# A change to a kernel

A Trainium2 kernel in raw Bass. Each change is traced through the code before it is run; then its result is given, and at the end why.

## The inputs

From the reference program:

~~~python
kernel_name = 'mk_gnn_preln_d1_gnn_r64_07be55'
~~~

The reference program's inputs, by name, type and shape:

~~~text
x: float32 [100000, 64]
src: int32 [50000]
dst: int32 [50000]
edge_attr_32: float32 [50000, 32]
L0_gnn_Wq: float32 [64, 128]
L0_gnn_bq: float32 [128]
L0_gnn_Wk: float32 [64, 128]
L0_gnn_bk: float32 [128]
L0_gnn_Wv: float32 [64, 128]
L0_gnn_bv: float32 [128]
L0_gnn_We: float32 [32, 128]
L0_gnn_Wp: float32 [128, 64]
L0_gnn_bp: float32 [64]
L0_gnn_ln1_g: float32 [64]
L0_gnn_ln1_b: float32 [64]
L0_gnn_ln2_g: float32 [64]
L0_gnn_ln2_b: float32 [64]
L0_gnn_W1: float32 [64, 64]
L0_gnn_b1: float32 [64]
L0_gnn_W2: float32 [64, 64]
L0_gnn_b2: float32 [64]
~~~

## The kernel

This version passes the check below. Parts that the changes do not touch are left out, as marked.

~~~python
import concourse.bass as bass
from concourse import mybir
from contextlib import ExitStack
def gnn_layer(nc, x, src, dst, eattr, Wq, bq, Wk, bk, Wv, bv, We, Wp, bp,
              g1, be1, g2, be2, W1, b1, W2, b2, ends, edge_rows, states, out):
    f32 = mybir.dt.float32
    i32 = mybir.dt.int32
    ALU = mybir.AluOpType
    ACT = mybir.ActivationFunctionType
    AX = mybir.AxisListType
    P = 128
    N, C = x.shape
    E, ED = eattr.shape
    H = 2
    HC = H * C
    NT, ET = 32, 8
    B = -(-E // (P * ET))
    EPP = B * ET
    PF = E // EPP
    EL = E - PF * EPP
    FULL_EA = EL // ET
    XT = 2 * ET
    ROWS = P * NT
    NB = -(-N // ROWS)
    LASTP = (N - (NB - 1) * ROWS) // NT
    NCH = NT // 8
    EPS = 1e-5
    FAR = float(2 ** 20)
    NEG = -1e30
    SW = HC + 2 * H
    assert NT == 2 * XT and PF == P - 1 and EL % ET == 0 and B % 2 == 1 and NB % 2 == 1
    assert (N - (NB - 1) * ROWS) % NT == 0
    KS = C + ED + 1
    KD = C + 1
    ctx = ExitStack()
    with ctx:
        def sb(name, shape, dt=f32):
            return ctx.enter_context(nc.sbuf_tensor(name, shape, dt))
        def pb(name, shape):
            return ctx.enter_context(nc.psum_tensor(name, shape, f32))
        def sem(name):
            return ctx.enter_context(nc.semaphore(name))
# ... lines 43 to 53 left out
        wq_s = sb("wq_s", [KD, HC])
        wkv_s = sb("wkv_s", [KS, 2, HC])
# ... lines 56 to 58 left out
        w1bd = sb("w1bd", [P, P])
# ... lines 60 to 81 left out
        DX = [sb(f"DX{i}", [P, NT, C]) for i in range(2)]
        DY = sb("DY", [P, NT, C])
        DO = [sb(f"DO{i}", [P, NT, C]) for i in range(2)]
        XO = [sb(f"XO{i}", [P, NT, C]) for i in range(2)]
        OUTS = sb("OUTS", [P, NCH, 8 * C])
# ... lines 87 to 97 left out
        G = [sb(f"G{i}", [P, XT, C]) for i in range(2)]
        X = [sb(f"X{i}", [P, XT, C]) for i in range(2)]
        XD = [sb(f"XD{i}", [P, ET, C]) for i in range(2)]
        Y = sb("Y", [P, XT, C])
        aug_s = [sb(f"aug_s{i}", [P, ET, KS]) for i in range(2)]
        aug_d = sb("aug_d", [P, ET, KD])
        HB = [sb(f"HB{i}", [P, ET, C]) for i in range(2)]
        OE = [sb(f"OE{i}", [P, ET, C]) for i in range(2)]
        OUTE = sb("OUTE", [P, 8 * C])
        rec = [sb(f"rec{i}", [P, ET, SW]) for i in range(2)]
# ... lines 108 to 114 left out
        OV = 2 * XT
        VN = OV + ET
# ... lines 117 to 119 left out
        srcT = DO[0][0:KS, 0:XT, :].rearrange("p (h t) c -> p h (t c)", h=2)
        dstT = DO[0][0:KD, XT:2 * XT, :].rearrange("p (h t) c -> p h (t c)", h=2)
        q_sb = DO[1][:, 0:XT, :].rearrange("p (h t) c -> p h (t c)", h=2)
        aggT = DO[1][:, XT:2 * XT, :].rearrange("p (h t) c -> p h (t c)", h=2)
        qk = DY[:, 0:XT, :].rearrange("p (t g) c -> p t (g c)", g=2)
        aggn = DY[:, XT:2 * XT, :].rearrange("p (t g) c -> p t (g c)", g=2)
# ... lines 126 to 130 left out
        rden = sb("rden", [P, 2, H, ET])
        z2e = sb("z2e", [P, 8 * C])
        z2eT = sb("z2eT", [P, 512])
# ... lines 134 to 152 left out
        tp = [pb(f"tp{i}", [P, 512]) for i in range(2)]
        k_ps = pb("k_ps", [P, 512])
        q_ps = pb("q_ps", [P, 512])
        v_ps = [pb(f"v_ps{i}", [P, 512]) for i in range(2)]
        hid_ps = pb("hid_ps", [P, 512])
# ... lines 158 to 192 left out
        eattr_in = [sem(f"eattr_in{i}") for i in range(2)]
        x_stats = sem("x_stats")
        x_sums = sem("x_sums")
        x_mean = sem("x_mean")
# ... lines 197 to 199 left out
        relued = sem("relued")
# ... lines 201 to 207 left out
        zsrc_ready = sem("zsrc_ready")
# ... lines 209 to 211 left out
        agg_T = sem("agg_T")
        src_ev, dst_ev = sem("src_ev"), sem("dst_ev")
        agg_ev = sem("agg_ev")
        q_mm, k_mm, v_mm = sem("q_mm"), sem("k_mm"), sem("v_mm")
        q_evac = sem("q_evac")
        qk_ready = sem("qk_ready")
# ... lines 218 to 225 left out
        rden_ready = sem("rden_ready")
        wv_ready = sem("wv_ready")
        chain = sem("chain")
        aggn_ready = sem("aggn_ready")
# ... lines 230 to 238 left out
        ze_ev = sem("ze_ev")
        hide_mm = sem("hide_mm")
# ... lines 241 to 265 left out
        f_out = sem("f_out")
        def wide(ap, n):
            return ap.unsqueeze(2).broadcast_to([ap.shape[0], ap.shape[1], n])
        def rows(ap, n):
            return ap.unsqueeze(1).broadcast_to([ap.shape[0], n, ap.shape[1]])
        def tiles(ap):
            return ap.rearrange("p (t c) -> p t c", c=C)
        def flat(ap):
            return ap.rearrange("p a t -> p (a t)")
        ea_main = eattr[0:PF * EPP, :].rearrange("(p t) c -> p t c", t=EPP)
        ea_last = eattr[PF * EPP:E, :].rearrange("(p t) c -> p t c", p=1)
        ECUT = PF // 16 * 16
        LCUT = LASTP // 16 * 16
        block = ctx.enter_context(nc.Block())
        @block.sync
        def _(sp):
            def load_nodes(d, par, tail=False, first=False):
                if not first:
                    sp.wait_ge(d_xused, d - 1)
                if tail:
                    xb = x[d * ROWS:N, :].rearrange("(p j) c -> p j c", j=NT)
                    sp.dma_start(DX[par][0:LCUT], xb[0:LCUT]).then_inc(d_in[par], 16)
                    sp.dma_start(DX[par][LCUT:LASTP], xb[LCUT:LASTP]).then_inc(d_in[par], 16)
                else:
                    xb = x[bass.ds(d * ROWS, ROWS), :].rearrange("(p j) c -> p j c", j=NT)
                    sp.dma_start(DX[par][0:P // 2], xb[0:P // 2]).then_inc(d_in[par], 16)
                    sp.dma_start(DX[par][P // 2:P], xb[P // 2:P]).then_inc(d_in[par], 16)
            def store_nodes(d, tail=False):
                for c in range(NCH):
                    sp.wait_ge(out_ready[c], d + 1)
                    t = slice(8 * c, 8 * c + 8)
                    if tail:
                        ob = out[d * ROWS:N, :].rearrange("(p j) c -> p j c", j=NT)[:, t]
                        sp.dma_start(ob[0:LCUT], tiles(OUTS[0:LCUT, c, :])).then_inc(stored[c], 16)
                        sp.dma_start(ob[LCUT:LASTP], tiles(OUTS[LCUT:LASTP, c, :]))\
                          .then_inc(stored[c], 16)
                    else:
                        ob = out[bass.ds(d * ROWS, ROWS), :].rearrange("(p j) c -> p j c", j=NT)
                        sp.dma_start(ob[:, t], tiles(OUTS[:, c, :])).then_inc(stored[c], 16)
            def load_edges(b, par, n, full=True, first=False):
                sp.wait_ge(ends_stored[par], 16 * n)
                if not first:
                    sp.wait_ge(relued, b - 1)
                sp.dma_start(X[par][:, :, :], ends[:, bass.ds(b * XT, XT), :])\
                  .then_inc(ends_in[par], 16)
                if not first:
                    sp.wait_ge(src_T, 2 * (b - 1))
                ea = aug_s[par][:, :, C:C + ED]
                sp.dma_start(ea[0:ECUT], ea_main[0:ECUT, bass.ds(b * ET, ET), :])\
                  .then_inc(eattr_in[par], 16)
                sp.dma_start(ea[ECUT:PF], ea_main[ECUT:PF, bass.ds(b * ET, ET), :])\
                  .then_inc(eattr_in[par], 16)
                sp.dma_start(ea[PF:P], ea_last[:, bass.ds(b * ET, ET) if full else slice(0, ET), :])\
                  .then_inc(eattr_in[par], 16)
            def load_targets(b, par, first=False):
                if not first:
                    sp.wait_ge(mlpe_mm, b - 1)
                sp.dma_start(XD[par][:, :, :], ends[:, bass.ds(b * XT + ET, ET), :])\
                  .then_inc(xd_in[par], 16)
            def store_targets(b):
                sp.wait_ge(oute_ready, b + 1)
                sp.dma_start(edge_rows[:, bass.ds(b * ET, ET), :], tiles(OUTE[:, :]))\
                  .then_inc(rows_stored, 16)
            def store_states(s, par):
                sp.wait_ge(chain, ET * (s + 1))
                sp.dma_start(states[:, bass.ds(s * ET, ET), :], rec[par][:, :, :])\
                  .then_inc(state_stored[par], 16)
# ... lines 333 to 383 left out
            store_nodes(NB - 1, tail=True)
            def step(s, par, n, load=True, targets=True, **kw):
                if load:
                    load_edges(s + 2, par, n + 1, **kw)
                load_targets(s, par, first=not targets)
                if targets:
                    store_targets(s - 2)
                store_states(s, par)
            step(0, 0, 1, targets=False)
            step(1, 1, 1, targets=False)
            SPLIT = (FULL_EA - 2) // 2
# ... lines 395 to 422 left out
            def tick(i, first=False):
                if not first:
                    pool.wait_ge(ticked, i)
                pool.tensor_tensor(ticks[:, 0:1], ticks[:, 1:2], ticks[:, 2:3], ALU.add)\
                    .then_inc(ticked, 1)
# ... lines 428 to 440 left out
            def keep_block(b, par, n, i):
                pool.wait_ge(gathered[par], 16 * XT * n)
                tick(i)
                pool.dma_start(ends[:, bass.ds(b * XT, XT), :], G[par][:, :, :])\
                    .then_inc(ends_stored[par], 16)
# ... lines 446 to 463 left out
            def fetch_rows(b, par, n, i, first=False):
                pool.wait_ge(rows_stored, 16 * (b + 1))
                if not first:
                    pool.wait_ge(scattered[par], 16 * ET * (n - 1))
                pool.tensor_copy(idx[par][:, 0:ET], scati[:, bass.ds(b * ET, ET)])\
                    .then_inc(idx_ready, 1)
                pool.wait_ge(idx_ready, B + b + 1)
                tick(i)
                pool.dma_start(G[par][:, 0:ET, :], edge_rows[:, bass.ds(b * ET, ET), :])\
                    .then_inc(rows_in[par], 16)
            def scatter_block(par, n, i):
                pool.wait_ge(rows_in[par], 16 * n)
                tick(i)
                for t in range(ET):
                    pool.indirect_dma_start(
                        out, bass.IndirectOffsetOnAxis(ap=idx[par][:, t:t + 1], axis=0),
                        G[par][:, t, :], None, bounds_check=last_row, oob_is_err=False)\
                        .then_inc(scattered[par], 16)
# ... lines 482 to 509 left out
        def _(pe):
            pe.wait_ge(consts_in, 16 * 21)
            pe.wait_ge(w_placed, 1)
            def fold(outp, m, i, n, edge):
                lc, lb, lo = pick[m]
                def r(t):
                    return flat(t[:, i:i + n, :])
                pe.matmul(outp, lc[:, :], r(gwqkv), start=True, stop=False)
                pe.matmul(outp, lb[:, :], r(wqkv), start=False, stop=False)
                if edge:
                    for a in range(n):
                        pe.matmul(outp[:, a * HC:(a + 1) * HC], place_edge[:, :], we[:, :],
                                  start=False, stop=False)
                pe.matmul(outp, lo[:, :], r(bqkv), start=False, stop=True)
# ... lines 524 to 529 left out
            def transposes(bank, m, srcs, done):
                for j, a in enumerate(srcs):
                    ins = pe.transpose(tp[bank][0:m, j * P:(j + 1) * P], a, ident[:, :])
                ins.then_inc(done, 1)
            def nodes_mlp(d, par, first=False):
                def turn(c):
                    pe.wait_ge(z2_ready[c], d + 1)
                    if c >= 2:
                        pe.wait_ge(z_ev[c - 2], d + 1)
                    elif not first:
                        pe.wait_ge(z_ev[c + 2], d)
                    transposes(c % 2, P, [z2[:, c, j * P:(j + 1) * P] for j in range(4)], z_T[c])
                def up(c):
                    pe.wait_ge(z_ev[c], d + 1)
                    if c >= 2:
                        pe.wait_ge(gelu_done[c - 2], d + 1)
                    pe.matmul(hid_b[c % 2][:, :], w1bd[:, :], z2T[:, c, :], start=True, stop=True)\
                      .then_inc(hid_mm[c], 1)
# ... lines 548 to 564 left out
                for c in range(NCH):
                    turn(c)
                    up(c)
                    if c:
                        down(c - 1)
                down(NCH - 1)
            nodes_mlp(0, 0, first=True)
            with pe.Fori(0, NB // 2) as k:
                nodes_mlp(2 * k + 1, 1)
                nodes_mlp(2 * k + 2, 0)
            for c in range(NCH):
                pe.wait_ge(out_ready[c], NB)
            def qkv(s, par, n, first=False):
                for h in range(2):
                    if h == 0:
                        pe.wait_ge(eattr_in[par], 48 * n)
                        pe.wait_ge(zsrc_ready, s + 1)
                        if not first:
                            pe.wait_ge(agg_ev, 2 * s)
                    else:
                        pe.wait_ge(src_ev, 2 * s + 1)
                    transposes(0, KS, [aug_s[par][:, 4 * h + j, :] for j in range(4)], src_T)
                    if h == 0:
                        pe.wait_ge(zdst_ready, s + 1)
                    else:
                        pe.wait_ge(dst_ev, 2 * s + 1)
                    transposes(1, KD, [aug_d[:, 4 * h + j, :] for j in range(4)], dst_T)
                    pe.wait_ge(src_ev, 2 * s + h + 1)
                    if not first:
                        pe.wait_ge(wv_ready, 2 * (s - 1) + h + 1)
                    for j in range(4):
                        ins = pe.matmul(v_ps[h][:, j * P:(j + 1) * P],
                                        srcT[:, h, j * P:(j + 1) * P],
                                        wkv_s[:, 1, :], start=True, stop=True)
                    ins.then_inc(v_mm, 1)
                    pe.wait_ge(dst_ev, 2 * s + h + 1)
                    if h or not first:
                        pe.wait_ge(q_evac, 2 * s + h)
                    for j in range(4):
                        ins = pe.matmul(q_ps[:, j * P:(j + 1) * P], dstT[:, h, j * P:(j + 1) * P],
                                        wq_s[:, :], start=True, stop=True)
                    ins.then_inc(q_mm, 1)
                    if h or not first:
                        pe.wait_ge(qk_ready, 2 * s + h)
                    for j in range(4):
                        ins = pe.matmul(k_ps[:, j * P:(j + 1) * P], srcT[:, h, j * P:(j + 1) * P],
                                        wkv_s[:, 0, :], start=True, stop=True)
                    ins.then_inc(k_mm, 1)
            def targets_mlp(s, par, n, qkv_done=True):
                if qkv_done:
                    pe.wait_ge(src_ev, 2 * s + 2)
                else:
                    pe.wait_ge(agg_ev, 2 * B)
                    pe.wait_ge(ze_ev, s - 2)
                pe.wait_ge(z2e_ready, s - 1)
                transposes(0, P, [z2e[:, j * P:(j + 1) * P] for j in range(4)], ze_T)
                pe.wait_ge(o_proj, s if qkv_done else B)
                if not qkv_done:
                    pe.wait_ge(oute_ready, s - 2)
                pe.wait_ge(xd_in[par], 16 * n)
                pe.matmul(res_ps[:, :], ones_row[:, :], flat(b2row[:, :, :]),
                          start=True, stop=False)
                pe.matmul(res_ps[:, :], ident[:, :], flat(XD[par][:, :, :]),
                          start=False, stop=False)
                pe.matmul(res_ps[:, :], ident[:, :], flat(OE[par][:, :, :]),
                          start=False, stop=False)
                pe.wait_ge(ze_ev, s - 1)
                pe.matmul(hid_ps[:, :], w1bd[:, :], z2eT[:, :], start=True, stop=True)\
                  .then_inc(hide_mm, 1)
                pe.wait_ge(gelue_done, s - 1)
                for j in range(4):
                    ins = pe.matmul(res_ps[:, j * P:(j + 1) * P], hide[:, j * P:(j + 1) * P],
                                    w2bd[:, :], start=False, stop=j == 3)
                ins.then_inc(mlpe_mm, 1)
            def project(s, mlp_before):
                pe.wait_ge(aggn_ready, s + 1)
                for h, bank in enumerate((1, 0)):
                    if mlp_before and bank == 0:
                        pe.wait_ge(ze_ev, s - 1)
                    transposes(bank, P, [aggn[:, 4 * h + j, :] for j in range(4)], agg_T)
                if mlp_before:
                    pe.wait_ge(oute_ready, s - 1)
                pe.matmul(res_ps[:, :], ones_row[:, :], flat(bprow[:, :, :]),
                          start=True, stop=False)
                for h in range(2):
                    pe.wait_ge(agg_ev, 2 * s + h + 1)
                    for j in range(4):
                        ins = pe.matmul(res_ps[:, (4 * h + j) * C:(4 * h + j + 1) * C],
                                        aggT[:, h, j * P:(j + 1) * P], wp[:, :],
                                        start=False, stop=h == 1 and j == 3)
                ins.then_inc(proj_mm, 1)
# ... lines 656 to 695 left out
        def _(act):
            def nodes_relu(d, par, c, early=False):
                if c % 2 == 0:
                    act.wait_ge(d_centered, 2 * d + c // 2 + 1)
                if c == 0:
                    act.wait_ge(d_rs, d + 1)
                    if not early:
                        act.wait_ge(d_xused, d - 1)
                for t in range(8 * c, 8 * c + 8):
                    ins = act.activation(DO[par][:, t, :], DY[:, t, :], ACT.Relu,
                                         scale=drs[:, t:t + 1])
                ins.then_inc(d_relued, 1)
            def nodes_step(d, par, relu=True, mlp=True, early=False):
                if relu:
                    act.wait_ge(d_xvar, d + 1)
                if mlp:
                    act.wait_ge(d_ovar, d)
                act.activation(dsd[:, :], dvars[:, :], ACT.Sqrt).then_inc(d_sd, 1)
                def turned(c):
                    act.wait_ge(z_T[c], d)
                    act.activation(z2T[:, c, :], tp[c % 2][:, :], ACT.Copy).then_inc(z_ev[c], 1)
                def out_chunk(c):
                    act.wait_ge(mlp_mm[c], d)
                    if not early:
                        act.wait_ge(stored[c], 16 * (d - 1))
                    act.activation(OUTS[:, c, :], res_b[c % 2][:, :], ACT.Copy)\
                       .then_inc(out_ready[c], 1)
                for c in range(NCH):
                    if relu:
                        nodes_relu(d, par, c, early)
                    if mlp and c == NCH // 2 - 1:
                        turned(0)
                if mlp:
                    for c in range(NCH):
                        if c:
                            turned(c)
                        if c >= 2:
                            out_chunk(c - 2)
                        act.wait_ge(hid_mm[c], d)
                        act.activation(hid[:, c, :], hid_b[c % 2][:, :], ACT.Gelu,
                                       bias=b1g[:, 0:1]).then_inc(gelu_done[c], 1)
                    out_chunk(NCH - 2)
                    out_chunk(NCH - 1)
            nodes_step(0, 0, mlp=False, early=True)
            nodes_step(1, 1, early=True)
            nodes_step(2, 0)
            with act.Fori(1, NB // 2) as k:
                nodes_step(2 * k + 1, 1)
                nodes_step(2 * k + 2, 0)
            nodes_step(NB, 1, relu=False)
            def evacuate_qkv(s):
                for h in range(2):
                    act.wait_ge(src_T, 2 * s + h + 1)
                    act.activation(srcT[:, h, :], tp[0][0:KS, :], ACT.Copy).then_inc(src_ev, 1)
                    act.wait_ge(dst_T, 2 * s + h + 1)
                    act.activation(dstT[:, h, :], tp[1][0:KD, :], ACT.Copy).then_inc(dst_ev, 1)
                    act.wait_ge(q_mm, 2 * s + h + 1)
                    act.activation(q_sb[:, h, :], q_ps[:, :], ACT.Copy).then_inc(q_evac, 1)
            def exps(s):
                act.wait_ge(ex_ready, s + 1)
                act.activation(cw[:, :, :, 1:ET + 1].rearrange("p a h t -> p (a h) t"),
                               ex[:, :, :, :].rearrange("p a h t -> p (a h) t"), ACT.Exp)\
                   .then_inc(cw_ready, 1)
            def relus(b, par):
                act.wait_ge(x_mean, b + 1)
                for t in range(XT):
                    ins = act.activation(Y[:, t, :], X[par][:, t, :], ACT.Relu,
                                         bias=nmean[:, t:t + 1])
                ins.then_inc(relued, 1)
            def turned(s):
                act.wait_ge(ze_T, s - 1)
                act.activation(z2eT[:, :], tp[0][:, :], ACT.Copy).then_inc(ze_ev, 1)
            def mlp(s, early=False):
                act.wait_ge(hide_mm, s - 1)
                act.activation(hide[:, :], hid_ps[:, :], ACT.Gelu, bias=b1g[:, 0:1])\
                   .then_inc(gelue_done, 1)
                act.wait_ge(mlpe_mm, s - 1)
                if not early:
                    act.wait_ge(rows_stored, 16 * (s - 2))
                act.activation(OUTE[:, :], res_ps[:, :], ACT.Copy).then_inc(oute_ready, 1)
            def roots(s, norms=True, targets=True):
                if norms:
                    act.wait_ge(y_var, s + 2)
                if targets:
                    act.wait_ge(o_var, s)
                act.activation(sd[:, :], vars_[:, :], ACT.Sqrt).then_inc(sd_ready, 1)
            def project(s):
                for h in range(2):
                    act.wait_ge(agg_T, 2 * s + h + 1)
                    act.activation(aggT[:, h, :], tp[1 - h][:, :], ACT.Copy).then_inc(agg_ev, 1)
            def step(s, par, with_mlp=True, early=False, norms=True, targets=True):
                evacuate_qkv(s)
                if with_mlp:
                    turned(s)
                if norms:
                    relus(s + 1, 1 - par)
                exps(s)
                if with_mlp:
                    mlp(s, early)
                roots(s, norms, targets)
                project(s)
            relus(0, 0)
            roots(-1, targets=False)
            step(0, 0, with_mlp=False, targets=False)
            step(1, 1, with_mlp=False)
            step(2, 0, early=True)
            step(3, 1)
            with act.Fori(2, B // 2) as k:
                step(2 * k, 0)
                step(2 * k + 1, 1)
            step(B - 1, 0, norms=False)
            turned(B)
# ... lines 808 to 817 left out
            act.wait_ge(f_zT, 1)
            act.activation(fzT[:, 0, :], v_ps[0][0:C, 0:P], ACT.Copy).then_inc(f_zev, 1)
            act.wait_ge(f_hid, 1)
            act.activation(fzT[:, 1, :], v_ps[1][0:C, P:2 * P], ACT.Gelu, bias=b1g[0:C, 0:1])\
               .then_inc(f_gelu, 1)
        @block.vector
        def _(dve):
            linked = [0]
            def link(ins):
                linked[0] += 1
                ins.then_inc(link_done, 1)
                dve.wait_ge(link_done, linked[0])
# ... lines 830 to 890 left out
            for h in range(2):
                a, z = h * C, (h + 1) * C
                dve.tensor_copy(w1bd[a:z, a:z], tp[0][a:z, 0:C])
            dve.tensor_tensor(b1g[:, :], b1col[:, :], hid_ps[:, 0:1], ALU.add).then_inc(w_ready, 1)
            def variances(st, w, sums, diff2, n, mean_to=None, mean_done=None, factor=0.5):
                dve.tensor_tensor(w[:, 1, :], st[:, :, 1], st[:, :, 4], ALU.subtract)
# ... lines 897 to 907 left out
            def nodes_statistics(d, par, n):
                dve.wait_ge(d_in[par], 32 * n)
                for t in range(NT):
                    ins = dve.bn_stats(dst_x[:, t, :], DX[par][:, t, :])
                ins.then_inc(d_xstats, 1)
            def nodes_bias(d, par):
                for c in range(NCH):
                    dve.wait_ge(d_relued, NCH * d + c + 1)
                    o = DO[par][:, 8 * c:8 * c + 8, :]
                    ins = dve.tensor_tensor(o, o, rows(bp_b[:, :], 8), ALU.add)
                ins.then_inc(d_biased, 1)
            def nodes_variances(d):
                dve.wait_ge(d_xstats, d + 1)
                variances(dst_x, dsm, d_xsums, d_xdiff2, d + 1, dmean[:, :], d_mean)\
                    .then_inc(d_xv64, 1)
                dve.wait_ge(d_xv64, d + 1)
                dve.tensor_scalar(dvars[:, 0:NT], dsm[:, 3, :], 1.0 / C, EPS, ALU.mult, ALU.add)\
                   .then_inc(d_xvar, 1)
            def nodes_second(d, par, early=False):
                dve.wait_ge(d_biased, d + 1)
                for t in range(NT):
                    ins = dve.bn_stats(dst_o[:, t, :], DO[par][:, t, :])
                ins.then_inc(d_ostats, 1)
                if not early:
                    dve.wait_ge(mlp_mm[NCH - 1], d - 1)
                dve.wait_ge(d_ostats, d + 1)
                variances(dst_o, dsm2, d_osums, d_odiff2, d + 1).then_inc(d_ov64, 1)
# ... lines 935 to 939 left out
            def nodes_center(d, par):
                dve.wait_ge(d_mean, d + 1)
                for a, z in ((0, NT // 2), (NT // 2, NT)):
                    dve.tensor_tensor(DY[:, a:z, :], DX[par][:, a:z, :], wide(dmean[:, a:z], C),
                                      ALU.subtract).then_inc(d_centered, 1)
            def nodes_roots(d):
                dve.wait_ge(d_sd, d + 1)
                dve.reciprocal(drs[:, :], dsd[:, :]).then_inc(d_rs, 1)
                dve.wait_ge(d_rs, d + 1)
            def nodes_z(d, par):
                for c in range(NCH):
                    dve.tensor_tensor(tiles(z2[:, c, :]), DO[par][:, 8 * c:8 * c + 8, :],
                                      wide(drs[:, NT + 8 * c:NT + 8 * c + 8], C), ALU.mult)\
                       .then_inc(z2_ready[c], 1)
            def nodes_step(d, par, n, early=False):
                nodes_statistics(d, par, n)
                nodes_bias(d - 1, 1 - par)
                nodes_variances(d)
                nodes_second(d - 1, 1 - par, early)
                nodes_center(d, par)
                nodes_roots(d)
                nodes_z(d - 1, 1 - par)
# ... lines 962 to 974 left out
            def inverse_roots(s):
                dve.wait_ge(sd_ready, s + 2)
                dve.reciprocal(rs[:, :], sd[:, :]).then_inc(rs_ready, 1)
                dve.wait_ge(rs_ready, s + 2)
            def x_statistics(b, par, a, z):
                for t in range(a, z):
                    ins = dve.bn_stats(xst[:, t, :], X[par][:, t, :])
                if z == XT:
                    ins.then_inc(x_stats, 1)
            def x_variances(b):
                dve.wait_ge(x_stats, b + 1)
                variances(xst, sm, x_sums, x_diff2, b + 1, nmean[:, :], x_mean, -0.5)\
                    .then_inc(x_v64, 1)
            def x_eps(b):
                dve.wait_ge(x_v64, b + 1)
                dve.tensor_scalar(vars_[:, 0:XT], sm[:, 3, :], 1.0 / C, EPS, ALU.mult, ALU.add)\
                   .then_inc(x_var, 1)
            def y_statistics(b, ts):
                for t in ts:
                    ins = dve.bn_stats(yst[:, t, :], Y[:, t, :])
                if ts[-1] == XT - 1:
                    ins.then_inc(y_stats, 1)
            def y_variances(b):
                dve.wait_ge(x_var, b + 1)
                dve.tensor_scalar(sm2[:, 0, :], vars_[:, 0:XT], EPS, None, ALU.mult)
                dve.wait_ge(y_stats, b + 1)
                variances(yst, sm2, y_sums, y_diff2, b + 1).then_inc(y_v64, 1)
                dve.wait_ge(y_v64, b + 1)
                dve.scalar_tensor_tensor(vars_[:, XT:OV], sm2[:, 3, :], 1.0 / C, sm2[:, 0, :],
                                         ALU.mult, ALU.add).then_inc(y_var, 1)
            def scale_rows(b, par):
                dve.tensor_tensor(aug_s[par][:, :, 0:C], Y[:, 0:ET, :],
                                  wide(rs[:, XT:XT + ET], C), ALU.mult).then_inc(zsrc_ready, 1)
                dve.tensor_tensor(aug_d[:, :, 0:C], Y[:, ET:XT, :],
                                  wide(rs[:, XT + ET:OV], C), ALU.mult).then_inc(zdst_ready, 1)
            def residual_rows(b, par):
                dve.tensor_tensor(HB[par][:, :, :], Y[:, ET:XT, :], wide(rs[:, ET:XT], C),
                                  ALU.mult).then_inc(h_ready, 1)
            def o_variances(s):
                dve.wait_ge(o_stats, s + 1)
                variances(ost, sm3, o_sums, o_diff2, s + 1).then_inc(o_v64, 1)
                dve.wait_ge(o_v64, s + 1)
                dve.tensor_scalar(vars_[:, OV:VN], sm3[:, 3, :], 1.0 / C, EPS, ALU.mult, ALU.add)\
                   .then_inc(o_var, 1)
            def z_second(s, par):
                dve.tensor_tensor(tiles(z2e[:, :]), OE[par][:, :, :], wide(rs[:, OV:VN], C),
                                  ALU.mult).then_inc(z2e_ready, 1)
            def products(s, h):
                dve.wait_ge(q_evac, 2 * s + h + 1)
                dve.wait_ge(k_mm, 2 * s + h + 1)
                dve.tensor_tensor(qk[:, 4 * h:4 * h + 4, :].rearrange("p t c -> p (t c)"),
                                  k_ps[:, :], q_sb[:, h, :], ALU.mult).then_inc(qk_ready, 1)
            def scores(s, par):
                dve.tensor_copy(alpha[:, :, 0:1], mx[1 - par][:, :, ET:ET + 1])
                dve.wait_ge(qk_ready, 2 * s + 2)
                dve.tensor_reduce(alpha[:, :, 1:ET + 1].rearrange("p h t -> p t h"),
                                  qk[:, :, :].rearrange("p t (h c) -> p t h c", h=H),
                                  AX.X, ALU.add).then_inc(alpha_ready, 1)
            def maxima(s, par):
                dve.wait_ge(alpha_ready, s + 1)
                dve.tensor_tensor_scan(flat(mx[par][:, :, :]),
                                       keepm[:, bass.ds(s, 1), :, :]
                                       .rearrange("p b h t -> p (b h t)"),
                                       flat(alpha[:, :, :]), NEG, ALU.add, ALU.max)\
                   .then_inc(mx_ready, 1)
            def exponents(s, par):
                m = mx[par]
                dve.wait_ge(mx_ready, s + 1)
                dve.tensor_tensor(ex[:, 0, :, :], m[:, :, 0:ET], m[:, :, 1:ET + 1],
                                  ALU.subtract).then_inc(mx_diff, 1)
                dve.tensor_tensor(ex[:, 1, :, :], alpha[:, :, 1:ET + 1], m[:, :, 1:ET + 1],
                                  ALU.subtract)
                dve.wait_ge(mx_diff, s + 1)
                dve.tensor_tensor(ex[:, 0, :, :], ex[:, 0, :, :],
                                  keepm[:, bass.ds(s, 1), :, 1:ET + 1]
                                  .rearrange("p b h t -> p (b h) t"), ALU.add)\
                   .then_inc(ex_ready, 1)
            def weighted_values(s, par, stores):
                R = rec[par]
                dve.wait_ge(cw_ready, s + 1)
                dve.tensor_copy(cw[:, 1, :, 0:1], den[1 - par][:, :, ET:ET + 1])\
                   .then_inc(den_prev_in, 1)
                if stores is not None:
                    dve.wait_ge(state_stored[par], 16 * stores)
                for h in range(2):
                    dve.wait_ge(v_mm, 2 * s + h + 1)
                    for g in range(H):
                        ins = dve.tensor_tensor(
                            R[:, 4 * h:4 * h + 4, g * C:(g + 1) * C],
                            v_ps[h][:, :].rearrange("p (t c) -> p t c", c=HC)
                            [:, :, g * C:(g + 1) * C],
                            wide(cw[:, 1, g, 1 + 4 * h:5 + 4 * h], C), ALU.mult)
                    ins.then_inc(wv_ready, 1)
                    if h == 0:
                        dve.wait_ge(den_prev_in, s + 1)
                        dve.tensor_tensor_scan(flat(den[par][:, :, :]), flat(cw[:, 0, :, :]),
                                               flat(cw[:, 1, :, :]), 0.0, ALU.mult, ALU.add)\
                           .then_inc(den_ready, 1)
            def sums(s, par, between):
                R = rec[par]
                dve.wait_ge(den_ready, s + 1)
                dve.tensor_scalar(rden[:, 0, :, :], den[par][:, :, 1:ET + 1], 1e-8,
                                  None, ALU.add).then_inc(den_eps, 1)
                dve.tensor_copy(R[:, :, HC:HC + H].rearrange("p t h -> p h t"),
                                mx[par][:, :, 1:ET + 1])
                dve.tensor_copy(R[:, :, HC + H:SW].rearrange("p t h -> p h t"),
                                den[par][:, :, 1:ET + 1])
                dve.wait_ge(den_eps, s + 1)
                dve.reciprocal(rden[:, 1, :, :], rden[:, 0, :, :]).then_inc(rden_ready, 1)
                dve.wait_ge(wv_ready, 2 * s + 2)
                for t in range(ET):
                    prev = rec[1 - par][:, ET - 1, :] if t == 0 else R[:, t - 1, :]
                    if t > 0:
                        dve.wait_ge(chain, ET * s + t)
                    for h in range(H):
                        a, z = h * C, (h + 1) * C
                        ins = dve.scalar_tensor_tensor(R[:, t, a:z], prev[:, a:z],
                                                       cw[:, 0, h, t + 1:t + 2], R[:, t, a:z],
                                                       ALU.mult, ALU.add)
                    ins.then_inc(chain, 1)
                    between(t)
            def averages(s, par):
                dve.wait_ge(chain, ET * (s + 1))
                dve.wait_ge(rden_ready, s + 1)
                for g in range(H):
                    a, z = g * C, (g + 1) * C
                    ins = dve.tensor_tensor(aggn[:, :, a:z], rec[par][:, :, a:z],
                                            wide(rden[:, 1, g, :], C), ALU.mult)
                ins.then_inc(aggn_ready, 1)
            def add_projection(s, par, first):
                if not first:
                    dve.wait_ge(mlpe_mm, s - 1)
                dve.wait_ge(h_ready, s + 1)
                dve.wait_ge(proj_mm, s + 1)
                dve.tensor_tensor(OE[par][:, :, :], tiles(res_ps[:, :]), HB[par][:, :, :],
                                  ALU.add).then_inc(o_proj, 1)
                dve.wait_ge(o_proj, s + 1)
                for t in range(ET):
                    ins = dve.bn_stats(ost[:, t, :], OE[par][:, t, :])
                ins.then_inc(o_stats, 1)
            def step(s, par, n=None, stores=None, early=False, norms=True, targets=True):
                b = s + 1
                if norms:
                    dve.wait_ge(ends_in[1 - par], 16 * n)
                    x_statistics(b, 1 - par, 0, XT)
                    x_variances(b)
                products(s, 0)
                if norms:
                    x_eps(b)
                products(s, 1)
                scores(s, par)
                if targets:
                    o_variances(s - 1)
                maxima(s, par)
                exponents(s, par)
                weighted_values(s, par, stores)
                if norms:
                    dve.wait_ge(relued, b + 1)
                sums(s, par, (lambda t: y_statistics(b, (2 * t, 2 * t + 1))) if norms
                     else lambda t: None)
                if norms:
                    y_variances(b)
                averages(s, par)
                inverse_roots(s)
                if norms:
                    scale_rows(b, 1 - par)
                if targets:
                    z_second(s - 1, 1 - par)
                if norms:
                    residual_rows(b, 1 - par)
                add_projection(s, par, early)
            dve.wait_ge(ends_in[0], 16)
            x_statistics(0, 0, 0, XT)
            x_variances(0)
            x_eps(0)
            dve.wait_ge(relued, 1)
            y_statistics(0, range(XT))
            y_variances(0)
            inverse_roots(-1)
            scale_rows(0, 0)
            residual_rows(0, 0)
            step(0, 0, 1, early=True, targets=False)
            step(1, 1, 2, early=True)
            with dve.Fori(1, B // 2) as k:
                step(2 * k, 0, k + 1, stores=k)
                step(2 * k + 1, 1, k + 2, stores=k)
            step(B - 1, 0, stores=B // 2, norms=False)
            o_variances(B - 1)
            inverse_roots(B)
            z_second(B - 1, 0)
            steps = [0]
            def flink(ins, to=None):
                if to is None:
                    steps[0] += 1
                    ins.then_inc(f_link, 1)
                    dve.wait_ge(f_link, steps[0])
                else:
                    ins.then_inc(to, 1)
# ... lines 1173 to 1237 left out
_W = ["Wq", "bq", "Wk", "bk", "Wv", "bv", "We", "Wp", "bp", "ln1_g", "ln1_b", "ln2_g", "ln2_b",
      "W1", "b1", "W2", "b2"]
_INS = ["x", "src", "dst", "edge_attr_32"] + [f"L0_gnn_{n}" for n in _W]
def kernel(**inputs):
# ... lines 1242 to 1248 left out
    for name in _INS:
        a = _np.ascontiguousarray(inputs[name])
        arrays[f"in_{name}"] = a
        args.append(nc.dram_tensor(f"in_{name}", a.shape, _mybir.dt.from_np(a.dtype),
# ... lines 1253 to 1256 left out
    ends = nc.dram_tensor("ends", (128, 2 * per, c), f32, kind="Internal").ap()
    edge_rows = nc.dram_tensor("edge_rows", (128, per, c), f32, kind="Internal").ap()
    states = nc.dram_tensor("states", (128, per, 2 * c + 4), f32, kind="Internal").ap()
    out = nc.dram_tensor("out_0", (n, c), f32, kind="ExternalOutput").ap()
# ... lines 1261 to 1264 left out
~~~

## The check

Each version is built for the chip and then run in the instruction-level simulator with its race detector on. The run must end, and the outputs must be finite and agree with the reference within bounds. A version can fail by a data race, a semaphore race, a deadlock, NaN or inf, wrong values, a read of memory that it has not written, or a refusal by the build. The simulator fills memory that was never written with NaN and refuses most reads of bytes that still belong to an earlier tile. The race detector takes semaphore waits and drains, with what follows from them, as order. Queue order serves between TensorE's matmuls and transposes, except in the row-tile case below; on another engine it does not order a compute instruction's write after an earlier compute instruction's read, whatever the distance. It also counts as data races, when nothing orders them, two engines on one PSUM bank and 32-partition quadrant, reads included; two matmuls from different row tiles of one tiling mode into one bank and quadrant; and two Pool instructions in which different Q7 cores both read or both write the same 16 partitions, the cores being counted from each operand's start partition. A wait on an engine's compute instruction covers its earlier compute instructions. Most reads of SBUF or PSUM bytes last written under another tensor's name are refused, padding included.

## Change 1, to the kernel above

~~~diff
--- before.py
+++ after.py
@@ -305,7 +305,7 @@
             def load_edges(b, par, n, full=True, first=False):
                 sp.wait_ge(ends_stored[par], 16 * n)
                 if not first:
-                    sp.wait_ge(relued, b - 1)
+                    sp.wait_ge(relued, 2 * b - 2)
                 sp.dma_start(X[par][:, :, :], ends[:, bass.ds(b * XT, XT), :])\
                   .then_inc(ends_in[par], 16)
                 if not first:
@@ -575,21 +575,36 @@
             for c in range(NCH):
                 pe.wait_ge(out_ready[c], NB)
             def qkv(s, par, n, first=False):
+                pe.wait_ge(eattr_in[par], 48 * n)
+                pe.wait_ge(zsrc_ready, s + 1)
+                if not first:
+                    pe.wait_ge(agg_ev, 2 * s)
                 for h in range(2):
-                    if h == 0:
-                        pe.wait_ge(eattr_in[par], 48 * n)
-                        pe.wait_ge(zsrc_ready, s + 1)
-                        if not first:
-                            pe.wait_ge(agg_ev, 2 * s)
-                    else:
+                    if h:
                         pe.wait_ge(src_ev, 2 * s + 1)
                     transposes(0, KS, [aug_s[par][:, 4 * h + j, :] for j in range(4)], src_T)
-                    if h == 0:
+                    if h:
+                        pe.wait_ge(dst_ev, 2 * s + 1)
+                    else:
                         pe.wait_ge(zdst_ready, s + 1)
-                    else:
-                        pe.wait_ge(dst_ev, 2 * s + 1)
                     transposes(1, KD, [aug_d[:, 4 * h + j, :] for j in range(4)], dst_T)
+                def q(h):
+                    pe.wait_ge(dst_ev, 2 * s + h + 1)
+                    if h or not first:
+                        pe.wait_ge(q_evac, 2 * s + h)
+                    for j in range(4):
+                        ins = pe.matmul(q_ps[:, j * P:(j + 1) * P], dstT[:, h, j * P:(j + 1) * P],
+                                        wq_s[:, :], start=True, stop=True)
+                    ins.then_inc(q_mm, 1)
+                def k(h):
                     pe.wait_ge(src_ev, 2 * s + h + 1)
+                    if h or not first:
+                        pe.wait_ge(qk_ready, 2 * s + h)
+                    for j in range(4):
+                        ins = pe.matmul(k_ps[:, j * P:(j + 1) * P], srcT[:, h, j * P:(j + 1) * P],
+                                        wkv_s[:, 0, :], start=True, stop=True)
+                    ins.then_inc(k_mm, 1)
+                def v(h):
                     if not first:
                         pe.wait_ge(wv_ready, 2 * (s - 1) + h + 1)
                     for j in range(4):
@@ -597,19 +612,12 @@
                                         srcT[:, h, j * P:(j + 1) * P],
                                         wkv_s[:, 1, :], start=True, stop=True)
                     ins.then_inc(v_mm, 1)
-                    pe.wait_ge(dst_ev, 2 * s + h + 1)
-                    if h or not first:
-                        pe.wait_ge(q_evac, 2 * s + h)
-                    for j in range(4):
-                        ins = pe.matmul(q_ps[:, j * P:(j + 1) * P], dstT[:, h, j * P:(j + 1) * P],
-                                        wq_s[:, :], start=True, stop=True)
-                    ins.then_inc(q_mm, 1)
-                    if h or not first:
-                        pe.wait_ge(qk_ready, 2 * s + h)
-                    for j in range(4):
-                        ins = pe.matmul(k_ps[:, j * P:(j + 1) * P], srcT[:, h, j * P:(j + 1) * P],
-                                        wkv_s[:, 0, :], start=True, stop=True)
-                    ins.then_inc(k_mm, 1)
+                q(0)
+                k(0)
+                q(1)
+                v(0)
+                k(1)
+                v(1)
             def targets_mlp(s, par, n, qkv_done=True):
                 if qkv_done:
                     pe.wait_ge(src_ev, 2 * s + 2)
@@ -618,6 +626,9 @@
                     pe.wait_ge(ze_ev, s - 2)
                 pe.wait_ge(z2e_ready, s - 1)
                 transposes(0, P, [z2e[:, j * P:(j + 1) * P] for j in range(4)], ze_T)
+                pe.wait_ge(ze_ev, s - 1)
+                pe.matmul(hid_ps[:, :], w1bd[:, :], z2eT[:, :], start=True, stop=True)\
+                  .then_inc(hide_mm, 1)
                 pe.wait_ge(o_proj, s if qkv_done else B)
                 if not qkv_done:
                     pe.wait_ge(oute_ready, s - 2)
@@ -628,17 +639,14 @@
                           start=False, stop=False)
                 pe.matmul(res_ps[:, :], ident[:, :], flat(OE[par][:, :, :]),
                           start=False, stop=False)
-                pe.wait_ge(ze_ev, s - 1)
-                pe.matmul(hid_ps[:, :], w1bd[:, :], z2eT[:, :], start=True, stop=True)\
-                  .then_inc(hide_mm, 1)
                 pe.wait_ge(gelue_done, s - 1)
                 for j in range(4):
                     ins = pe.matmul(res_ps[:, j * P:(j + 1) * P], hide[:, j * P:(j + 1) * P],
                                     w2bd[:, :], start=False, stop=j == 3)
                 ins.then_inc(mlpe_mm, 1)
             def project(s, mlp_before):
-                pe.wait_ge(aggn_ready, s + 1)
                 for h, bank in enumerate((1, 0)):
+                    pe.wait_ge(aggn_ready, 2 * s + h + 1)
                     if mlp_before and bank == 0:
                         pe.wait_ge(ze_ev, s - 1)
                     transposes(bank, P, [aggn[:, 4 * h + j, :] for j in range(4)], agg_T)
@@ -721,19 +729,19 @@
                     act.activation(OUTS[:, c, :], res_b[c % 2][:, :], ACT.Copy)\
                        .then_inc(out_ready[c], 1)
                 for c in range(NCH):
-                    if relu:
-                        nodes_relu(d, par, c, early)
-                    if mlp and c == NCH // 2 - 1:
-                        turned(0)
-                if mlp:
-                    for c in range(NCH):
-                        if c:
-                            turned(c)
+                    if relu and c < NCH // 2:
+                        nodes_relu(d, par, 2 * c, early)
+                    if mlp:
+                        turned(c)
                         if c >= 2:
                             out_chunk(c - 2)
+                    if relu and c < NCH // 2:
+                        nodes_relu(d, par, 2 * c + 1, early)
+                    if mlp:
                         act.wait_ge(hid_mm[c], d)
                         act.activation(hid[:, c, :], hid_b[c % 2][:, :], ACT.Gelu,
                                        bias=b1g[:, 0:1]).then_inc(gelu_done[c], 1)
+                if mlp:
                     out_chunk(NCH - 2)
                     out_chunk(NCH - 1)
             nodes_step(0, 0, mlp=False, early=True)
@@ -749,6 +757,7 @@
                     act.activation(srcT[:, h, :], tp[0][0:KS, :], ACT.Copy).then_inc(src_ev, 1)
                     act.wait_ge(dst_T, 2 * s + h + 1)
                     act.activation(dstT[:, h, :], tp[1][0:KD, :], ACT.Copy).then_inc(dst_ev, 1)
+                for h in range(2):
                     act.wait_ge(q_mm, 2 * s + h + 1)
                     act.activation(q_sb[:, h, :], q_ps[:, :], ACT.Copy).then_inc(q_evac, 1)
             def exps(s):
@@ -756,9 +765,10 @@
                 act.activation(cw[:, :, :, 1:ET + 1].rearrange("p a h t -> p (a h) t"),
                                ex[:, :, :, :].rearrange("p a h t -> p (a h) t"), ACT.Exp)\
                    .then_inc(cw_ready, 1)
-            def relus(b, par):
-                act.wait_ge(x_mean, b + 1)
-                for t in range(XT):
+            def relus(b, par, half):
+                if half == 0:
+                    act.wait_ge(x_mean, b + 1)
+                for t in range(half * ET, (half + 1) * ET):
                     ins = act.activation(Y[:, t, :], X[par][:, t, :], ACT.Relu,
                                          bias=nmean[:, t:t + 1])
                 ins.then_inc(relued, 1)
@@ -779,22 +789,25 @@
                 if targets:
                     act.wait_ge(o_var, s)
                 act.activation(sd[:, :], vars_[:, :], ACT.Sqrt).then_inc(sd_ready, 1)
-            def project(s):
-                for h in range(2):
-                    act.wait_ge(agg_T, 2 * s + h + 1)
-                    act.activation(aggT[:, h, :], tp[1 - h][:, :], ACT.Copy).then_inc(agg_ev, 1)
+            def project(s, h):
+                act.wait_ge(agg_T, 2 * s + h + 1)
+                act.activation(aggT[:, h, :], tp[1 - h][:, :], ACT.Copy).then_inc(agg_ev, 1)
             def step(s, par, with_mlp=True, early=False, norms=True, targets=True):
                 evacuate_qkv(s)
                 if with_mlp:
                     turned(s)
                 if norms:
-                    relus(s + 1, 1 - par)
+                    relus(s + 1, 1 - par, 0)
                 exps(s)
+                if norms:
+                    relus(s + 1, 1 - par, 1)
                 if with_mlp:
                     mlp(s, early)
+                project(s, 0)
                 roots(s, norms, targets)
-                project(s)
-            relus(0, 0)
+                project(s, 1)
+            relus(0, 0, 0)
+            relus(0, 0, 1)
             roots(-1, targets=False)
             step(0, 0, with_mlp=False, targets=False)
             step(1, 1, with_mlp=False)
@@ -991,6 +1004,8 @@
                    .then_inc(x_var, 1)
             def y_statistics(b, ts):
                 for t in ts:
+                    if t % ET == 0:
+                        dve.wait_ge(relued, 2 * b + t // ET + 1)
                     ins = dve.bn_stats(yst[:, t, :], Y[:, t, :])
                 if ts[-1] == XT - 1:
                     ins.then_inc(y_stats, 1)
@@ -1070,6 +1085,17 @@
                         dve.tensor_tensor_scan(flat(den[par][:, :, :]), flat(cw[:, 0, :, :]),
                                                flat(cw[:, 1, :, :]), 0.0, ALU.mult, ALU.add)\
                            .then_inc(den_ready, 1)
+            def averages(s, par, half):
+                R = rec[par]
+                dve.wait_ge(chain, ET * s + 4 * half + 4)
+                if half == 0:
+                    dve.wait_ge(rden_ready, s + 1)
+                t = slice(4 * half, 4 * half + 4)
+                for g in range(H):
+                    a, z = g * C, (g + 1) * C
+                    ins = dve.tensor_tensor(aggn[:, t, a:z], R[:, t, a:z],
+                                            wide(rden[:, 1, g, t], C), ALU.mult)
+                ins.then_inc(aggn_ready, 1)
             def sums(s, par, between):
                 R = rec[par]
                 dve.wait_ge(den_ready, s + 1)
@@ -1093,14 +1119,8 @@
                                                        ALU.mult, ALU.add)
                     ins.then_inc(chain, 1)
                     between(t)
-            def averages(s, par):
-                dve.wait_ge(chain, ET * (s + 1))
-                dve.wait_ge(rden_ready, s + 1)
-                for g in range(H):
-                    a, z = g * C, (g + 1) * C
-                    ins = dve.tensor_tensor(aggn[:, :, a:z], rec[par][:, :, a:z],
-                                            wide(rden[:, 1, g, :], C), ALU.mult)
-                ins.then_inc(aggn_ready, 1)
+                    if t == 3:
+                        averages(s, par, 0)
             def add_projection(s, par, first):
                 if not first:
                     dve.wait_ge(mlpe_mm, s - 1)
@@ -1118,6 +1138,8 @@
                     dve.wait_ge(ends_in[1 - par], 16 * n)
                     x_statistics(b, 1 - par, 0, XT)
                     x_variances(b)
+                if targets:
+                    add_projection(s - 1, 1 - par, early)
                 products(s, 0)
                 if norms:
                     x_eps(b)
@@ -1128,13 +1150,11 @@
                 maxima(s, par)
                 exponents(s, par)
                 weighted_values(s, par, stores)
-                if norms:
-                    dve.wait_ge(relued, b + 1)
                 sums(s, par, (lambda t: y_statistics(b, (2 * t, 2 * t + 1))) if norms
                      else lambda t: None)
                 if norms:
                     y_variances(b)
-                averages(s, par)
+                averages(s, par, 1)
                 inverse_roots(s)
                 if norms:
                     scale_rows(b, 1 - par)
@@ -1142,12 +1162,10 @@
                     z_second(s - 1, 1 - par)
                 if norms:
                     residual_rows(b, 1 - par)
-                add_projection(s, par, early)
             dve.wait_ge(ends_in[0], 16)
             x_statistics(0, 0, 0, XT)
             x_variances(0)
             x_eps(0)
-            dve.wait_ge(relued, 1)
             y_statistics(0, range(XT))
             y_variances(0)
             inverse_roots(-1)
@@ -1155,10 +1173,13 @@
             residual_rows(0, 0)
             step(0, 0, 1, early=True, targets=False)
             step(1, 1, 2, early=True)
-            with dve.Fori(1, B // 2) as k:
+            step(2, 0, 2, stores=1, early=True)
+            step(3, 1, 3, stores=1)
+            with dve.Fori(2, B // 2) as k:
                 step(2 * k, 0, k + 1, stores=k)
                 step(2 * k + 1, 1, k + 2, stores=k)
             step(B - 1, 0, stores=B // 2, norms=False)
+            add_projection(B - 1, 0, False)
             o_variances(B - 1)
             inverse_roots(B)
             z_second(B - 1, 0)
~~~

### Trace

1. Hunks in order.
- SP `load_edges`: the X reload waits for `relued` 2b-2 instead of b-1.
- PE `qkv`: all four transpose groups come first, then q(0), k(0), q(1), v(0), k(1), v(1). This touches tp, q_ps, k_ps and v_ps.
- PE `targets_mlp`: the hid_ps matmul moves ahead of the `o_proj` wait.
- PE `project`: `aggn_ready` is waited per half.
- ACT `nodes_step`: relus are interleaved with the MLP chunks.
- ACT edge phase: q evacuation follows all transposes, relus and `project` are halved, and `roots` sits between the project halves.
- DVE: `y_statistics` waits for `relued` itself, `averages` is halved, `add_projection(s-1)` moves into step s, steps 2 and 3 are peeled, and a last `add_projection(B-1)` is added.

2. `relued` count. Each block now increments twice, so block b-2 is finished at 2(b-1) = 2b-2, which is the new SP wait: b=2 waits 2, b=3 waits 4. `if t % ET == 0` fires at t=0 (2b+1) and t=8 (2b+2). In a step, pairs (0,1) and (8,9) reach these at chain t=0 and t=4. At b=0, `range(XT)` waits 1 then 2. Could half 1 of Y overwrite rows still read by `residual_rows(b-1)`? `x_mean` b+1 is incremented in the following DVE step, after those reads, and half 1 follows half 0 on ACT. Closed.

3. `qkv` operands. tp[0] and tp[1] at h=0 are free by `agg_ev` 2s, and at h=1 by `src_ev` and `dst_ev` 2s+1. q(h) waits `dst_ev` 2s+h+1 and `q_evac` 2s+h. k(h) waits `src_ev` 2s+h+1 and `qk_ready` 2s+h. v(0) carries no `src_ev` wait of its own, but k(0) ahead of it on PE has waited for 2s+1, and k(1) covers v(1). v_ps reuse keeps `wv_ready`. At s=5 the values are q_evac 10, qk_ready 10, wv_ready 9 and 10.

4. Does the new order cycle? ACT finishes src0, dst0, src1 and dst1 from transposes alone, then q0. PE q(1) needs q_evac 2s+1, which is q0. k(1) needs products(s,0), which needs q0 and k(0). q_sb reuse: PE's `zsrc_ready` s+1 comes after products(s-1) on DVE, so the ACT write follows those reads. aug_d is rewritten only after DVE has waited for `v_mm`, later on PE than the transposes. No cycle.

5. Early hid matmul. `ze_ev` s-1 provides z2eT. The previous reader of hid_ps is the Gelu, for which the previous `targets_mlp` waited (`gelue_done` s-2). ACT's `turned(s)` precedes its exps, so the wait needs nothing later from PE. res_ps is still first written behind `o_proj`.

6. `add_projection(s-1)` in step s. Step 1 calls it for 0 and step 2 for 1, both early; step 3 calls it for 2 with `mlpe_mm` 1. That value is the MLP of target 0, the former owner of OE[0]. In a middle step s=10 it writes OE[1] for 9 after `mlpe_mm` 8, which covers target 7. In step B-1 it handles B-2, and the added call handles B-1 with `mlpe_mm` B-2. `o_variances(s-1)` follows it in each step.

7. HB[1-par] is read there and rewritten by `residual_rows(s+1, 1-par)` in the same step. DVE queue order does not order a write after a read. `dve.wait_ge(o_proj, s + 1)`, with that function's s, waits for the reading instruction itself. Closed. ost is safe too: its previous reader is followed by the `o_v64` wait in the preceding step.

8. res_ps. Can project(1) overwrite projection 0 before DVE reads it, since no MLP precedes? PE waits for `aggn_ready` 3, which DVE issues in step 1 after add_projection(0) and its `o_proj` wait. From s=2 on, `targets_mlp(s)` waits `o_proj` s, and `project` waits `oute_ready` s-1, the ACT read. No bank pair is left open.

9. `averages` halves. Half 0 runs after t=3, waits chain 8s+4 and `rden_ready`, and reads R[:,0:4]. Half 1 waits 8s+8. `rden[:, 1, g, t]` is [P,4], and `wide` makes it [P,4,C], matching. PE reads groups 0-3 at 2s+1 and 4-7 at 2s+2. aggn reuse: add_projection(s-1) in step s waited `proj_mm` s, after the old transposes. tp[1] is free by q(1)'s `dst_ev`, and tp[0] by k(1)'s `src_ev` or by `ze_ev`.

10. Cross-engine wait cycle with `roots` between the project halves. ACT project(s,0) needs `agg_T` 2s+1. PE needs `aggn_ready` 2s+1, issued mid-chain on DVE, before `inverse_roots(s)` waits for `sd_ready`. DVE's chain needs `relued` 2b+2, which ACT gives before `mlp`. PE's `targets_mlp(s)` needs `o_proj` s, now at the start of DVE step s; that needs project(s-1), already past on PE since `qkv(s)` waits `agg_ev` 2s. `roots(s)` needs `y_var` s+2, and DVE reaches it without anything from roots(s). The PE step loop is left out; the printed waits themselves fix this order.

11. z2e reuse by z_second(s-1): `inverse_roots(s)` waits for roots(s), behind ACT `turned(s)` and hence `ze_T`. Tail: targets_mlp(B) waits `agg_ev` 2B and `o_proj` B, which the added call supplies. ACT lines 808 to 817 are left out.

12. Peeled steps: k=1 gives n=2 and 3 with stores=1, as written; the loop then starts at 2, as on ACT.

13. Nodes. With NCH=4 ACT runs relu 0, z0, relu 1, gelu 0, relu 2, z1, relu 3, gelu 1, then the old order. Relu order stays 0..3, so `d_relued` indices hold, and `d_centered` is waited at 0 and 2. DVE issues both centers and `nodes_z` without needing relus of the same d. DY and drs are rewritten after later `d_relued` and `d_sd` waits. `down` is partly left out, but the z, gelu and out sequence on ACT is unchanged.

14. No fault remains. The riskiest access is the HB rewrite in the step that now reads it, closed by the `o_proj` wait inside `add_projection`; next is the project(1) write to res_ps, closed by `aggn_ready` 3. The forecast is that the version passes, with left-out lines as the remaining doubt.

Verdict before the run: it passes the check (chance of passing: 88 in 100).

### Result

The version passed the check.

## Why change 1 passed

A near version failed with a data race:

~~~text
RaceCondition: Single-core race (core 0)
WRITE(X0) without proper synchronization with prior op READ(X0) which is Activation instruction #1135, but this WRITE is only synchronized with Activation instructions through #1134. The current op is SDMA packets on HWDGE queue of SP (qSPDynamicHW) engines 0,1,2,3,4,5,6,7,8,9,10,11,12,13,14,15 (#190 on engine 0).
Prior Instruction I-2227 : ACT Activation out=[dt.float32@Y_set+512:[[1024, 128], [1, 64]]] in=[dt.float32@X0_set+512:[[1024, 128], [1, 64]], dt.float32@nmean_set+8:[[16, 128], [1, 1]], 1, 0] func=ActivationFunctionType.Relu 
[cut]
~~~

From that version to this one:

~~~diff
--- before.py
+++ after.py
@@ -306,5 +306,5 @@
                 sp.wait_ge(ends_stored[par], 16 * n)
                 if not first:
-                    sp.wait_ge(relued, b - 1)
+                    sp.wait_ge(relued, 2 * b - 2)
                 sp.dma_start(X[par][:, :, :], ends[:, bass.ds(b * XT, XT), :])\
                   .then_inc(ends_in[par], 16)
~~~

The place that could most easily break is the reload of `X[par]`. `relus` is now issued in halves, and each half ends in `ins.then_inc(relued, 1)`, so a block raises `relued` by 2 rather than 1. The load of block b overwrites the buffer of block b-2, whose 16 reads are finished only at 2(b-1). `sp.wait_ge(relued, 2 * b - 2)` asks for exactly that: 2 for b=2, 4 for b=3.

The near version kept `sp.wait_ge(relued, b - 1)`. For b=2 that waits for 1, which only the first half of block 0 supplies. The message fits. The unordered read is `X0_set+512` with `nmean_set+8`; 512 is 8 times 64, so this is tile t=8, the first of the second half. The DMA is synchronized "through #1134", likely the t=7 relu that carries the first increment, and the read is #1135. The message does not print b; b=2 is likely. In the kernel before the change, one increment per block made b-1 sufficient.

The deciding rule comes from the code's counts and the message: a wait orders only what its value covers. The DVE side was recounted too: `dve.wait_ge(relued, 2 * b + t // ET + 1)` waits 2b+1 before tile 0 and 2b+2 before tile 8.

The trace in hindsight. Step 2 decided it: it recounted `relued` at two per block and matched 2b-2 to the end of block b-2, the very line in which the near version differs. Step 14 ranked the HB rewrite as riskiest instead, but the X reload had already been closed. 

Steps 10, 11 and 13 rested partly on left-out code: the PE step loop, ACT's tail and `down`. The pass settles those doubts for the simulator only; a chip was not run.

To carry over. When one increment per block is split into one per half, recount every wait on that semaphore, including the DMA queue's wait that frees the input buffer, and check which instruction each value covers.
